# A change to a kernel

A Trainium2 kernel in Tile for eight cores. Each change is traced through the code before it is run; then its result is given, and at the end why.

## The inputs

From the reference program:

~~~python
kernel_name = 'mk_cond_resid_d1_seqx_r4_ac04f9'
~~~

The reference program's inputs, by name, type and shape, before any split over the cores:

~~~text
x: bfloat16 [32, 64, 1024]
cond_512: bfloat16 [32, 128]
L0_cond_weights: bfloat16 [4, 64, 64, 3]
L0_cond_biases: bfloat16 [4, 64]
L0_cond_mod_w: bfloat16 [4, 64, 128]
L0_cond_mod_b: bfloat16 [4, 64]
~~~

## The kernel

This version passes the check below.

~~~python
import concourse.bass as bass
from concourse import mybir
from concourse.libnrt import (
    PhysicalAddress,
    get_dma_mask_from_physical,
    logical_to_physical_core_id,
)
F32 = mybir.dt.float32
BF16 = mybir.dt.bfloat16
ACT = mybir.ActivationFunctionType
OP = mybir.AluOpType
E = mybir.EngineType
L = 1024
PAD = 3
EPS = 1e-8 * 64 * 9
CK = [1.0, 6.0, 15.0, 20.0, 15.0, 6.0, 1.0]
CHUNKS = [(256, 256, 1, 0), (512, 256, 1, 0), (0, 256, 2, 768)]
PIECES = [(252, 516), (0, 252), (516, 1024)]
GROUPS = [(1, 4), (4, 8)]
def input_shard_spec():
    ax = ("core_a", "core_b", "hbm")
    return {"x": (ax, None, None), "cond_512": (ax, None)}
def kernel(tc, ins, outs):
    nc = tc.nc
    x, style = ins["x"], ins["cond_512"]
    w, bias = ins["L0_cond_weights"], ins["L0_cond_biases"]
    mw, mb = ins["L0_cond_mod_w"], ins["L0_cond_mod_b"]
    out = outs[0]
    pe, dve, act, pool = nc.tensor, nc.vector, nc.scalar, nc.gpsimd
    H = (slice(0, 64), slice(64, 128))
    with tc.sbuf_pool(name="sb", bufs=1) as sb, tc.psum_pool(name="ps", bufs=1) as ps:
        n_bank = [0]
        def bank(shape, tag="bank", bufs=5):
            n_bank[0] += 1
            return ps.tile(shape, F32, name=f"bk{n_bank[0]}", tag=tag, bufs=bufs)
        edge_bank = lambda shape: bank(shape, "edge", 2)
        T = lambda shape, dt, name: sb.tile(shape, dt, name=name)
        zero = T([128, 64], BF16, "zero")
        STY = T([128, 128], BF16, "STY")
        MB = T([128, 64], BF16, "MB")
        BI = T([128, 64], BF16, "BI")
        warm = T([128, 1], F32, "warm")
        eps = T([128, 1], F32, "eps")
        mw_sb = T([128, 2, 128], BF16, "mw_sb")
        w_sb = T([128, 4, 192], BF16, "w_sb")
        X = T([128, 2, L], BF16, "X")
        ident = T([128, 128], BF16, "ident")
        CI = T([64, 7, 64], BF16, "CI")
        Y = T([128, 2, L + 2 * PAD], BF16, "Y")
        Z = T([128, 2, 20], F32, "Z")
        Y2 = T([128, 2, 16], BF16, "Y2")
        Y3 = T([128, 2, 16], F32, "Y3")
        csz = [wd * ns for _, wd, ns, _ in CHUNKS]
        Rcv = [T([128, 7, 2, c], BF16, f"rcv{j}") for j, c in enumerate(csz)]
        O = [T([128, 2, c], BF16, f"O{j}") for j, c in enumerate(csz)]
        styT = T([128, 2, 2, 2], BF16, "styT")
        sty8 = styT[:].rearrange("p h a t -> p (h a t)")
        mwT = T([128, 4, 64], BF16, "mwT")
        WT = T([128, 4, 3, 64], BF16, "WT")
        SQ = T([64, 4, 3, 64], BF16, "SQ")
        s2q = T([64, 4, 8], BF16, "s2q")
        s16 = T([128, 4, 4], F32, "s16")
        sq = T([128, 4, 8], F32, "sq")
        d16 = T([128, 4, 8], F32, "d16")
        mbT = T([128, 4], F32, "mbT")
        W1s = T([128, 2, 3, 64], BF16, "W1s")
        W4s = T([128, 3, 64], F32, "W4s")
        B0 = T([128, 2, 3, 64], BF16, "B0")
        V = T([128, 2, 5, 64], BF16, "V")
        W2c = T([128, 9, 64], BF16, "W2c")
        G = T([128, 2, 7, 64], BF16, "G")
        e23 = T([128, 2], F32, "e23")
        dd = T([128, 2], F32, "dd")
        db = T([128, 2], F32, "db")
        sc2 = T([128, 2, 2], F32, "sc2")
        sv = T([64, 8], BF16, "sv")
        v3 = T([64, 8], F32, "v3")
        v3b = T([64, 8], BF16, "v3b")
        bt = T([128, 2], F32, "bt")
        btt = T([128, 2], F32, "btt")
        XB = T([128, 2, L], F32, "XB")
        XE = T([128, 2, 2, 2], F32, "XE")
        XBe = T([128, 2, 2, 5], BF16, "XBe")
        wv = w[:, :, :, :].rearrange("l o c k -> o l (c k)")
        xv = x[:, :, :].rearrange("(t h) c l -> t (h c) l", h=2)
        wk = lambda rows, l, k: w_sb[rows, l].rearrange("p (c k) -> p k c", k=3)[:, k]
        flat = lambda ap: ap.rearrange("p a b c -> p (a b c)")
        def bc(ap, n):
            return ap.unsqueeze(2).to_broadcast([ap.shape[0], 2, n])
        with tc.collective(
            replica_groups=[list(range(8))], shared_outs=[r[:] for r in Rcv], sems=7 * len(CHUNKS)
        ) as cc, tc.manual_schedule(engines={E.PE, E.DVE, E.Activation, E.Pool, E.SP}):
            S = bank([128, 512], "small", 1)
            psv = S[:, 0:32].rearrange("p (l n) -> p l n", l=4)
            p_mb = S[:, 32:36]
            p_st = S[:, 40:48].rearrange("p (a h t) -> p a h t", a=2, h=2)
            pdv = S[:, 64:96].rearrange("p (l n) -> p l n", l=4)
            p_b = S[:, 96:104]
            p_b2 = S[:, 104:106]
            def mm2(dst, lhsT, rhs, **kw):
                for c in range(2):
                    pe.matmul(dst[H[c]], lhsT, rhs, **kw)
            def fill(n, cols):
                for _ in range(n):
                    mm2(S[:, 256 : 256 + cols], zero[:], zero[:, 0:1].to_broadcast([128, cols]), start=True, stop=True)
            dve.memset(zero[:], 0.0)
            dve.memset(STY[:], 0.0)
            dve.memset(eps[:], EPS)
            dve.memset(MB[:], 0.0)
            dve.memset(BI[:], 0.0)
            nc.sync.dma_start(out=STY[0:4], in_=style[:, :])
            nc.scalar.dma_start(
                out=mw_sb[:], in_=mw[:, :, :].rearrange("l c s -> (l c) s").rearrange("(p a) s -> p a s", a=2)
            )
            act.activation(warm[:], zero[:, 0:1], ACT.Sqrt)
            nc.sync.dma_start(out=w_sb[0:64], in_=wv)
            nc.scalar.dma_start(out=X[:, 0], in_=xv[0])
            nc.sync.dma_start(out=MB[0:4], in_=mb[:, :])
            nc.scalar.dma_start(out=BI[0:4], in_=bias[:, :])
            nc.sync.dma_start(out=X[:, 1], in_=xv[1])
            pool.memset(ident[:], 0.0)
            pool.affine_select(
                out=ident[:], in_=ident[:], compare_op=OP.not_equal, fill=1.0,
                base=0, pattern=[[-1, 128]], channel_multiplier=1,
            )
            nc.gpsimd.dma_start(out=w_sb[64:128, 1:3], in_=wv[:, 1:3])
            for ap in (Z[:], Y2[:], Y3[:], Y[:, :, 0:PAD], Y[:, :, L + PAD :]):
                pool.memset(ap, 0.0)
            for k in range(7):
                dve.tensor_scalar(CI[:, k], ident[0:64, 0:64], CK[k] / 32.0, None, op0=OP.mult)
            fill(8, 256)
            pe.matmul(p_st[:, 0], STY[:], ident[:, 0:4], start=True, stop=True)
            pe.matmul(p_st[:, 1], STY[:], ident[:, 0:4].rearrange("p (t h) -> p h t", t=2), start=True, stop=True)
            dve.tensor_copy(styT[:].rearrange("p h a t -> p a h t"), p_st)
            p_mw = bank([128, 2, 128])
            for a in range(2):
                pe.matmul(p_mw[:, a], mw_sb[:, a], ident[:], start=True, stop=True)
            mwv = mwT[:].rearrange("p l c -> p (l c)").rearrange("p (q a) -> p a q", a=2)
            dve.tensor_copy(mwv[:, :, 64:128], p_mw[:, :, 64:128])
            act.copy(mwv[:, :, 0:64], p_mw[:, :, 0:64])
            p_w23 = bank([128, 2, 3, 64])
            p_w01 = bank([128, 2, 3, 64])
            p_wt = {0: p_w01[:, 0], 1: p_w01[:, 1], 2: p_w23[:, 0], 3: p_w23[:, 1]}
            for l in (2, 3, 0, 1):
                for k in range(3):
                    mm2(p_wt[l][:, k], wk(H[0], l, k), ident[0:64, 0:64], start=True, stop=True)
            act.activation(SQ[:, 2], p_wt[2][0:64], ACT.Square)
            dve.tensor_copy(WT[:, 3], p_wt[3])
            for l in range(4):
                mm2(psv[:, l], MB[:], ident[:, l : l + 1].to_broadcast([128, 8]), start=(l == 0), stop=False, skip_group_check=True)
            for l in (2, 3, 0, 1):
                kw = dict(start=False, stop=True, skip_group_check=True)
                pe.matmul(psv[H[0], l], mwT[:, l], sty8, **kw)
                pe.matmul(psv[H[1], l, 0:4], mwT[:, l], sty8[:, 4:8], **kw)
            act.activation(s2q[:], psv[0:64], ACT.Square)
            dve.tensor_copy(s16[:], psv[:, :, 0:4])
            act.activation(SQ[:, 0:2], p_w01[0:64], ACT.Square)
            pool.tensor_scalar(W4s[:], WT[:, 3], s16[:, 3, 1:2], None, op0=OP.mult)
            pool.tensor_tensor(e23[:], s16[:, 2, 2:4], s16[:, 1, 2:4], op=OP.mult)
            pool.tensor_tensor(SQ[:, 3], WT[0:64, 3], WT[0:64, 3], op=OP.mult)
            for t in range(2):
                act.activation(W1s[:, t], p_wt[0], ACT.Copy, scale=s16[:, 0, 2 + t : 3 + t])
            pA = edge_bank([128, 5, 64])
            pB = edge_bank([128, 4, 64])
            first = {0: True, 1: True}
            def blur_w(t):
                for par in (0, 1):
                    Ks = list(range(par, 7, 2))
                    u0 = Ks[0] - t
                    up = u0 % 2
                    pos = (u0 + 2) // 2 if up == 0 else (u0 + 1) // 2
                    mm2(
                        (pA if up == 0 else pB)[:, pos : pos + len(Ks)], wk(H[0], 1, t), CI[:, par:7:2],
                        start=first[up], stop=(t == 1), skip_group_check=True,
                    )
                    first[up] = False
            def demod(l):
                for k in range(3):
                    kw = dict(start=(k == 0), stop=(k == 2), skip_group_check=True)
                    pe.matmul(pdv[H[0], l], SQ[:, l, k], s2q[:, l], **kw)
                    pe.matmul(pdv[H[1], l, 0:4], SQ[:, l, k], s2q[:, l, 4:8], **kw)
            def rsqrt(rows, l, cols):
                act.activation(sq[rows, l, cols], pdv[rows, l, cols], ACT.Sqrt, bias=eps[rows])
                dve.reciprocal(d16[rows, l, cols], sq[rows, l, cols])
            blur_w(2)
            demod(2)
            rsqrt(slice(0, 128), 2, slice(0, 4))
            dve.tensor_scalar(B0[:, 0], WT[:, 3], s16[:, 3, 0:1], d16[:, 2, 0:1], op0=OP.mult, op1=OP.mult)
            act.activation(B0[:, 1], W4s[:], ACT.Copy, scale=d16[:, 2, 1:2])
            blur_w(0)
            blur_w(1)
            mm2(p_mb, BI[:], ident[:, 0:4], start=True, stop=True)
            demod(0)
            demod(1)
            dve.tensor_copy(mbT[:], p_mb)
            act.copy(W2c[:, 0:5], pA[:])
            dve.tensor_copy(W2c[:, 5:9], pB[:])
            pV = [bank([128, 5, 64]) for _ in range(2)]
            for t3 in range(3):
                for r in range(2):
                    for c in range(2):
                        pe.matmul(
                            pV[r][H[c], t3 : t3 + 3], wk(H[r], 2, t3), B0[H[r], c],
                            start=(t3 == 0), stop=(t3 == 2), skip_group_check=True,
                        )
            demod(3)
            rsqrt(slice(0, 128), slice(0, 2), slice(0, 4))
            dve.tensor_tensor(dd[:], d16[:, 0, 0:2], d16[:, 1, 0:2], op=OP.mult)
            dve.tensor_scalar(db[:], d16[:, 1, 0:2], mbT[:, 0:1], None, op0=OP.mult)
            for s0 in range(2):
                dve.tensor_scalar(V[:, 0, s0:5:2], pV[0][:, s0:5:2], e23[:, 0:1], None, op0=OP.mult)
                act.activation(V[:, 1, s0:5:2], pV[1][:, s0:5:2], ACT.Copy, scale=e23[:, 1:2])
            act.activation(sv[:], psv[0:64, 2], ACT.Copy, scale=mbT[0:64, 1:2])
            act.copy(WT[:, 2], p_wt[2])
            def conv1(j, on_dve):
                c0, c1 = PIECES[j]
                p = [bank([128, 512]) for _ in range(2)]
                for i, q in enumerate((0, -1, 1)):
                    lo, hi = max(c0, -q), min(c1, L - q)
                    for r in range(2):
                        for c in range(2):
                            pe.matmul(
                                p[r][H[c], lo - c0 : hi - c0], W1s[H[r], c, q + 1], X[H[r], c, lo + q : hi + q],
                                start=(i == 0), stop=(i == 2), skip_group_check=True,
                            )
                for r in range(2):
                    dst, src = Y[:, r, PAD + c0 : PAD + c1], p[r][:, 0 : c1 - c0]
                    if r in on_dve:
                        dve.tensor_scalar(dst, src, dd[:, r : r + 1], db[:, r : r + 1], op0=OP.mult, op1=OP.add)
                    else:
                        act.activation(dst, src, ACT.Identity, scale=dd[:, r : r + 1], bias=db[:, r : r + 1])
            conv1(0, (0,))
            pG = [bank([128, 7, 64]) for _ in range(2)]
            us = [-2, 0, 2, 4, 6, -1, 1, 3, 5]
            def g_part(lst):
                for i in lst:
                    u = us[i]
                    s0 = u % 2
                    ns = 3 if s0 == 0 else 2
                    q0 = (s0 + u - 4) // 2 + 3
                    for r in range(2):
                        for c in range(2):
                            pe.matmul(
                                pG[r][H[c], q0 : q0 + ns], W2c[H[r], i], V[H[r], c, s0:5:2],
                                start=(i == 0), stop=(i == 8), skip_group_check=True,
                            )
            g_part(range(9))
            for k in range(3):
                pe.matmul(p_b[0:64], WT[0:64, 2, k], sv[:], start=(k == 0), stop=(k == 2))
            rsqrt(slice(0, 64), 2, slice(4, 8))
            rsqrt(slice(0, 128), 3, slice(0, 4))
            dve.scalar_tensor_tensor(v3[:], p_b[0:64], 2.0, d16[0:64, 2], op0=OP.mult, op1=OP.mult)
            dve.scalar_tensor_tensor(v3b[:], v3[:], mbT[0:64, 2:3], psv[0:64, 3], op0=OP.add, op1=OP.mult)
            for k in range(3):
                for c in range(2):
                    pe.matmul(
                        p_b2[H[c]], WT[0:64, 3, k], v3b[:, 4 * c + 2 : 4 * c + 4], start=(k == 0), stop=(k == 2)
                    )
            for a, b in ((0, 4), (4, 7)):
                dve.tensor_copy(G[:, 0, a:b], pG[0][:, a:b])
                act.copy(G[:, 1, a:b], pG[1][:, a:b])
            dve.tensor_tensor(bt[:], p_b2, d16[:, 3, 2:4], op=OP.mult)
            dve.tensor_scalar(btt[:], bt[:], mbT[:, 3:4], None, op0=OP.add)
            def xb(a, b, t, eng):
                if eng is act:
                    act.activation(XB[:, t, a:b], X[:, t, a:b], ACT.Identity, bias=btt[:, t : t + 1])
                else:
                    eng.tensor_scalar(XB[:, t, a:b], X[:, t, a:b], btt[:, t : t + 1], None, op0=OP.add)
            xb(256, 512, 0, act)
            xb(256, 512, 1, act)
            def main(j):
                c0, wd, ns, stride = CHUNKS[j]
                n = wd * ns
                p = [bank([128, n]) for _ in range(2)]
                order = [3, 0, 1, 2, 4, 5, 6]
                for i, q in enumerate(order):
                    for r in range(2):
                        for c in range(2):
                            src = Y[H[r], c, c0 + q : c0 + q + max(n, (ns - 1) * stride + wd)]
                            if ns > 1:
                                src = bass.AP(src.tensor, src.offset, [list(src.ap[0]), [stride, ns], [1, wd]])
                            pe.matmul(p[r][H[c]], G[H[r], c, q], src, start=(i == 0), stop=(i == 6))
                return p
            def finish(j, p):
                c0, wd, ns, stride = CHUNKS[j]
                for r in range(2):
                    sc = d16[:, 3, 2 + r : 3 + r]
                    for s_ in range(ns):
                        a, b, o_ = c0 + s_ * stride, c0 + s_ * stride + wd, s_ * wd
                        lo, hi = (2 if a == 0 else 0), (wd - 2 if b == L else wd)
                        dve.scalar_tensor_tensor(
                            O[j][:, r, o_ + lo : o_ + hi], p[r][:, o_ + lo : o_ + hi], sc,
                            XB[:, r, a + lo : a + hi], op0=OP.mult, op1=OP.add,
                        )
            def send(j):
                for arm in tc.SwitchCoreId([E.Pool], n=256):
                    rank = arm.logical % 8
                    node = arm.node_id_4
                    phys = [logical_to_physical_core_id(arm.logical - rank + i, node) for i in range(8)]
                    if rank:
                        pa = PhysicalAddress.from_phys(phys[0], node_id=node)
                        cc.remote_dma(
                            Rcv[j][:, rank - 1], O[j][:], remote_sem=cc.sems[7 * j + rank - 1],
                            pid=pa.pnc, routing_id=pa.rid,
                            dma_engine_mask=get_dma_mask_from_physical(phys[rank], phys[0]),
                        )
                    else:
                        cc.wait_entry_barrier(synchronizes=[Rcv[j][:]])
                        for s in range(7):
                            n = get_dma_mask_from_physical(phys[s + 1], phys[0]).bit_count()
                            cc.wait_inc(cc.sems[7 * j + s], n, acquire=[Rcv[j][:, s]])
            ov = out[:, :, :].rearrange("(q h) c l -> (h c) q l", h=2)
            pid = nc.sync.partition_id()
            def store(j, r0, r1):
                c0, wd, ns, stride = CHUNKS[j]
                src = O[j][:] if r0 == 0 else Rcv[j][:, r0 - 1 : r1 - 1].rearrange("p r t c -> p (r t) c")
                for s_ in range(ns):
                    a = c0 + s_ * stride
                    nc.sync.dma_start(
                        out=ov[:, 2 * r0 : 2 * r1, a : a + wd], in_=src[:, :, s_ * wd : (s_ + 1) * wd],
                        cond=(pid == 0),
                    )
            conv1(1, ())
            p0 = main(0)
            conv1(2, ())
            finish(0, p0)
            send(0)
            xe_src = X[:].rearrange("p t (a b) -> p t a b", b=2)[:, :, 0:512:511]
            pool.tensor_scalar(XE[:], xe_src, mbT[:, 3:4], None, op0=OP.add)
            pool.tensor_scalar(sc2[:, 0], s16[:, 2, 0:2], 0.25, None, op0=OP.mult)
            pool.tensor_scalar(sc2[:, 1], s16[:, 3, 0:2], 0.125, None, op0=OP.mult)
            xb(512, 768, 0, act)
            xb(512, 768, 1, act)
            for a, b in ((0, 256), (768, 1024)):
                for t in range(2):
                    xb(a, b, t, act)
            pz = [edge_bank([128, 2, 2, 10]) for r in range(2)]
            for r in range(2):
                for k, o_, n, a in ((0, 0, 5, 1), (2, 0, 5, 0), (1, 1, 4, 1)):
                    e0 = Y[H[r], 0, PAD - 1 + a : PAD - 1 + a + n]
                    e4 = bass.AP(e0.tensor, e0.offset, [list(e0.ap[0]), [L + 2 * PAD, 2], [L - 4, 2], [1, n]])
                    pe.matmul(
                        pz[r][H[r], :, :, o_ : o_ + 2 * n - 1 : 2], wk(H[r], 1, k), e4,
                        start=(k == 0), stop=(k == 1), skip_group_check=True,
                    )
            p1 = main(1)
            for r in range(2):
                for sd in range(2):
                    dve.tensor_tensor(
                        Z[H[r], :, 1 + 9 * sd : 10 + 9 * sd], pz[r][H[r], :, sd, 0:9], bc(s16[H[r], 1, 0:2], 9),
                        op=OP.mult,
                    )
            dve.tensor_scalar(Z[:, :, 1:19], Z[:, :, 1:19], mbT[:, 1:2], None, op0=OP.add)
            def blur(dst, src4, n, sc, nm):
                a = T([128, 2, 2, n], F32, nm + "a")
                b = T([128, 2, 2, n], F32, nm + "b")
                dve.tensor_tensor(a[:], src4[:, :, :, 1 : 1 + n], src4[:, :, :, 2 : 2 + n], op=OP.add)
                dve.tensor_tensor(b[:], src4[:, :, :, 0:n], src4[:, :, :, 3 : 3 + n], op=OP.add)
                dve.scalar_tensor_tensor(flat(a[:]), flat(a[:]), 3.0, flat(b[:]), op0=OP.mult, op1=OP.add)
                dve.tensor_tensor(dst, a[:].rearrange("p t s n -> p t (s n)"), bc(sc, 2 * n), op=OP.mult)
            blur(Y2[:, :, 1:15], Z[:].rearrange("p t (s e) -> p t s e", s=2), 7, sc2[:, 0], "b2")
            finish(1, p1)
            send(1)
            p3 = [edge_bank([128, 2, 2, 6]) for r in range(2)]
            y2v = Y2[:].rearrange("p t (s e) -> p t s e", s=2)
            for r in range(2):
                for k in range(3):
                    pe.matmul(p3[r][H[r]], WT[H[r], 2, k], y2v[H[r], :, :, k : k + 6], start=(k == 0), stop=(k == 2))
            p2 = main(2)
            for r in range(2):
                dve.tensor_tensor(
                    Y3[H[r], :, 2:14], p3[r][H[r]].rearrange("p t s n -> p t (s n)"), bc(d16[H[r], 2, 0:2], 12),
                    op=OP.mult,
                )
            dve.tensor_scalar(Y3[:, :, 2:14], Y3[:, :, 2:14], mbT[:, 2:3], None, op0=OP.add)
            blur(
                XBe[:].rearrange("p t s n -> p t (s n)"), Y3[:].rearrange("p t (s e) -> p t s e", s=2),
                5, sc2[:, 1], "b3",
            )
            p4 = [edge_bank([128, 2, 2]) for r in range(2)]
            for k in range(3):
                for r in range(2):
                    for c in range(2):
                        pe.matmul(
                            p4[r][H[c]], WT[H[r], 3, k], XBe[H[r], c, :, k : k + 3 : 2],
                            start=(k == 0), stop=(k == 2),
                        )
            finish(2, p2)
            for r in range(2):
                for sd in range(2):
                    dve.scalar_tensor_tensor(
                        O[2][:, r, 510 * sd : 510 * sd + 2], p4[r][:, sd], d16[:, 3, 2 + r : 3 + r], XE[:, r, sd],
                        op0=OP.mult, op1=OP.add,
                    )
            send(2)
            store(0, 0, 1)
            store(1, 0, 1)
            for j in range(3):
                if j == 2:
                    store(2, 0, 1)
                for g in GROUPS:
                    store(j, *g)
~~~

## The check

Each version is built for the chip and then run in the instruction-level simulator with its race detector on. The run must end, and the outputs must be finite and agree with the reference within bounds. A version can fail by a data race, a semaphore race, a deadlock, NaN or inf, wrong values, a read of memory that it has not written, or a refusal by the build. The simulator fills memory that was never written with NaN and refuses most reads of bytes that still belong to an earlier tile. Tile gives a tile its slot at its first write; tiles of one tag take their slots in the order in which the code first writes them, while other ready work may be reordered; a deadlock over slots is found when the kernel is built. The race detector takes semaphore waits and drains, with what follows from them, as order. Queue order serves between TensorE's matmuls and transposes, except in the row-tile case below; on another engine it does not order a compute instruction's write after an earlier compute instruction's read, whatever the distance. It also counts as data races, when nothing orders them, two engines on one PSUM bank and 32-partition quadrant, reads included; two matmuls from different row tiles of one tiling mode into one bank and quadrant; and two Pool instructions in which different Q7 cores both read or both write the same 16 partitions, the cores being counted from each operand's start partition. A wait on an engine's compute instruction covers its earlier compute instructions. Most reads of SBUF or PSUM bytes last written under another tensor's name are refused, padding included.

## Change 1, to the kernel above

~~~diff
--- before.py
+++ after.py
@@ -102,22 +102,22 @@
                     pe.matmul(dst[H[c]], lhsT, rhs, **kw)
             def fill(n, cols):
                 for _ in range(n):
-                    mm2(S[:, 256 : 256 + cols], zero[:], zero[:, 0:1].to_broadcast([128, cols]), start=True, stop=True)
+                    mm2(junk[:, 0:cols], zero[:], zero[:, 0:1].to_broadcast([128, cols]), start=True, stop=True)
             dve.memset(zero[:], 0.0)
             dve.memset(STY[:], 0.0)
             dve.memset(eps[:], EPS)
             dve.memset(MB[:], 0.0)
             dve.memset(BI[:], 0.0)
-            nc.sync.dma_start(out=STY[0:4], in_=style[:, :])
             nc.scalar.dma_start(
                 out=mw_sb[:], in_=mw[:, :, :].rearrange("l c s -> (l c) s").rearrange("(p a) s -> p a s", a=2)
             )
+            nc.scalar.dma_start(out=w_sb[0:64], in_=wv)
+            nc.sync.dma_start(out=STY[0:4], in_=style[:, :])
+            nc.sync.dma_start(out=MB[0:4], in_=mb[:, :])
+            nc.sync.dma_start(out=BI[0:4], in_=bias[:, :])
+            nc.sync.dma_start(out=X[:, 0], in_=xv[0])
+            nc.sync.dma_start(out=X[:, 1], in_=xv[1])
             act.activation(warm[:], zero[:, 0:1], ACT.Sqrt)
-            nc.sync.dma_start(out=w_sb[0:64], in_=wv)
-            nc.scalar.dma_start(out=X[:, 0], in_=xv[0])
-            nc.sync.dma_start(out=MB[0:4], in_=mb[:, :])
-            nc.scalar.dma_start(out=BI[0:4], in_=bias[:, :])
-            nc.sync.dma_start(out=X[:, 1], in_=xv[1])
             pool.memset(ident[:], 0.0)
             pool.affine_select(
                 out=ident[:], in_=ident[:], compare_op=OP.not_equal, fill=1.0,
@@ -128,16 +128,28 @@
                 pool.memset(ap, 0.0)
             for k in range(7):
                 dve.tensor_scalar(CI[:, k], ident[0:64, 0:64], CK[k] / 32.0, None, op0=OP.mult)
-            fill(8, 256)
-            pe.matmul(p_st[:, 0], STY[:], ident[:, 0:4], start=True, stop=True)
-            pe.matmul(p_st[:, 1], STY[:], ident[:, 0:4].rearrange("p (t h) -> p h t", t=2), start=True, stop=True)
-            dve.tensor_copy(styT[:].rearrange("p h a t -> p a h t"), p_st)
+            junk = edge_bank([128, 512])
+            fill(9, 256)
             p_mw = bank([128, 2, 128])
             for a in range(2):
                 pe.matmul(p_mw[:, a], mw_sb[:, a], ident[:], start=True, stop=True)
+            pe.matmul(p_st[:, 0], STY[:], ident[:, 0:4], start=True, stop=True)
+            pe.matmul(p_st[:, 1], STY[:], ident[:, 0:4].rearrange("p (t h) -> p h t", t=2), start=True, stop=True)
             mwv = mwT[:].rearrange("p l c -> p (l c)").rearrange("p (q a) -> p a q", a=2)
             dve.tensor_copy(mwv[:, :, 64:128], p_mw[:, :, 64:128])
             act.copy(mwv[:, :, 0:64], p_mw[:, :, 0:64])
+            dve.tensor_copy(styT[:].rearrange("p h a t -> p a h t"), p_st)
+            for l in range(4):
+                mm2(
+                    psv[:, l], MB[:], ident[:, l : l + 1].to_broadcast([128, 8]),
+                    start=(l == 0), stop=False, skip_group_check=True,
+                )
+            for l in (2, 3, 1, 0):
+                kw = dict(start=False, stop=True, skip_group_check=True)
+                pe.matmul(psv[H[0], l], mwT[:, l], sty8, **kw)
+                pe.matmul(psv[H[1], l, 0:4], mwT[:, l], sty8[:, 4:8], **kw)
+            act.activation(s2q[:], psv[0:64], ACT.Square)
+            dve.tensor_copy(s16[:], psv[:, :, 0:4])
             p_w23 = bank([128, 2, 3, 64])
             p_w01 = bank([128, 2, 3, 64])
             p_wt = {0: p_w01[:, 0], 1: p_w01[:, 1], 2: p_w23[:, 0], 3: p_w23[:, 1]}
@@ -145,25 +157,32 @@
                 for k in range(3):
                     mm2(p_wt[l][:, k], wk(H[0], l, k), ident[0:64, 0:64], start=True, stop=True)
             act.activation(SQ[:, 2], p_wt[2][0:64], ACT.Square)
-            dve.tensor_copy(WT[:, 3], p_wt[3])
-            for l in range(4):
-                mm2(psv[:, l], MB[:], ident[:, l : l + 1].to_broadcast([128, 8]), start=(l == 0), stop=False, skip_group_check=True)
-            for l in (2, 3, 0, 1):
-                kw = dict(start=False, stop=True, skip_group_check=True)
-                pe.matmul(psv[H[0], l], mwT[:, l], sty8, **kw)
-                pe.matmul(psv[H[1], l, 0:4], mwT[:, l], sty8[:, 4:8], **kw)
-            act.activation(s2q[:], psv[0:64], ACT.Square)
-            dve.tensor_copy(s16[:], psv[:, :, 0:4])
-            act.activation(SQ[:, 0:2], p_w01[0:64], ACT.Square)
-            pool.tensor_scalar(W4s[:], WT[:, 3], s16[:, 3, 1:2], None, op0=OP.mult)
+            dve.tensor_copy(WT[:, 2:4], p_w23[:])
+            dve.tensor_scalar(W4s[:], p_wt[3], s16[:, 3, 1:2], None, op0=OP.mult)
             pool.tensor_tensor(e23[:], s16[:, 2, 2:4], s16[:, 1, 2:4], op=OP.mult)
             pool.tensor_tensor(SQ[:, 3], WT[0:64, 3], WT[0:64, 3], op=OP.mult)
-            for t in range(2):
-                act.activation(W1s[:, t], p_wt[0], ACT.Copy, scale=s16[:, 0, 2 + t : 3 + t])
+            def demod(l):
+                for k in range(3):
+                    kw = dict(start=(k == 0), stop=(k == 2), skip_group_check=True)
+                    pe.matmul(pdv[H[0], l], SQ[:, l, k], s2q[:, l], **kw)
+                    pe.matmul(pdv[H[1], l, 0:4], SQ[:, l, k], s2q[:, l, 4:8], **kw)
+            def root(rows, l, cols):
+                act.activation(sq[rows, l, cols], pdv[rows, l, cols], ACT.Sqrt, bias=eps[rows])
+            def recip(rows, l, cols):
+                dve.reciprocal(d16[rows, l, cols], sq[rows, l, cols])
+            ALL, HALF, C4, C8 = slice(0, 128), slice(0, 64), slice(0, 4), slice(4, 8)
+            demod(2)
+            root(ALL, 2, C4)
+            recip(ALL, 2, C4)
+            act.activation(SQ[:, 0:2], p_w01[0:64], ACT.Square)
+            dve.tensor_scalar(B0[:, 0], WT[:, 3], s16[:, 3, 0:1], d16[:, 2, 0:1], op0=OP.mult, op1=OP.mult)
+            act.activation(B0[:, 1], W4s[:], ACT.Copy, scale=d16[:, 2, 1:2])
+            dve.tensor_scalar(W1s[:, 0], p_wt[0], s16[:, 0, 2:3], None, op0=OP.mult)
+            act.activation(W1s[:, 1], p_wt[0], ACT.Copy, scale=s16[:, 0, 3:4])
             pA = edge_bank([128, 5, 64])
             pB = edge_bank([128, 4, 64])
             first = {0: True, 1: True}
-            def blur_w(t):
+            for t in (2, 0, 1):
                 for par in (0, 1):
                     Ks = list(range(par, 7, 2))
                     u0 = Ks[0] - t
@@ -174,27 +193,7 @@
                         start=first[up], stop=(t == 1), skip_group_check=True,
                     )
                     first[up] = False
-            def demod(l):
-                for k in range(3):
-                    kw = dict(start=(k == 0), stop=(k == 2), skip_group_check=True)
-                    pe.matmul(pdv[H[0], l], SQ[:, l, k], s2q[:, l], **kw)
-                    pe.matmul(pdv[H[1], l, 0:4], SQ[:, l, k], s2q[:, l, 4:8], **kw)
-            def rsqrt(rows, l, cols):
-                act.activation(sq[rows, l, cols], pdv[rows, l, cols], ACT.Sqrt, bias=eps[rows])
-                dve.reciprocal(d16[rows, l, cols], sq[rows, l, cols])
-            blur_w(2)
-            demod(2)
-            rsqrt(slice(0, 128), 2, slice(0, 4))
-            dve.tensor_scalar(B0[:, 0], WT[:, 3], s16[:, 3, 0:1], d16[:, 2, 0:1], op0=OP.mult, op1=OP.mult)
-            act.activation(B0[:, 1], W4s[:], ACT.Copy, scale=d16[:, 2, 1:2])
-            blur_w(0)
-            blur_w(1)
-            mm2(p_mb, BI[:], ident[:, 0:4], start=True, stop=True)
-            demod(0)
-            demod(1)
-            dve.tensor_copy(mbT[:], p_mb)
-            act.copy(W2c[:, 0:5], pA[:])
-            dve.tensor_copy(W2c[:, 5:9], pB[:])
+            dve.tensor_copy(W2c[:, 0:5], pA[:])
             pV = [bank([128, 5, 64]) for _ in range(2)]
             for t3 in range(3):
                 for r in range(2):
@@ -203,15 +202,21 @@
                             pV[r][H[c], t3 : t3 + 3], wk(H[r], 2, t3), B0[H[r], c],
                             start=(t3 == 0), stop=(t3 == 2), skip_group_check=True,
                         )
-            demod(3)
-            rsqrt(slice(0, 128), slice(0, 2), slice(0, 4))
-            dve.tensor_tensor(dd[:], d16[:, 0, 0:2], d16[:, 1, 0:2], op=OP.mult)
-            dve.tensor_scalar(db[:], d16[:, 1, 0:2], mbT[:, 0:1], None, op0=OP.mult)
-            for s0 in range(2):
+            mm2(p_mb, BI[:], ident[:, 0:4], start=True, stop=True)
+            demod(0)
+            demod(1)
+            def v_evac(s0):
                 dve.tensor_scalar(V[:, 0, s0:5:2], pV[0][:, s0:5:2], e23[:, 0:1], None, op0=OP.mult)
                 act.activation(V[:, 1, s0:5:2], pV[1][:, s0:5:2], ACT.Copy, scale=e23[:, 1:2])
+            v_evac(0)
+            root(ALL, slice(0, 2), C4)
+            dve.tensor_copy(W2c[:, 5:9], pB[:])
+            v_evac(1)
+            dve.tensor_copy(mbT[:], p_mb)
+            recip(ALL, slice(0, 2), C4)
+            dve.tensor_scalar(db[:], d16[:, 1, 0:2], mbT[:, 0:1], None, op0=OP.mult)
+            dve.tensor_tensor(dd[:], d16[:, 0, 0:2], d16[:, 1, 0:2], op=OP.mult)
             act.activation(sv[:], psv[0:64, 2], ACT.Copy, scale=mbT[0:64, 1:2])
-            act.copy(WT[:, 2], p_wt[2])
             def conv1(j, on_dve):
                 c0, c1 = PIECES[j]
                 p = [bank([128, 512]) for _ in range(2)]
@@ -230,35 +235,36 @@
                     else:
                         act.activation(dst, src, ACT.Identity, scale=dd[:, r : r + 1], bias=db[:, r : r + 1])
             conv1(0, (0,))
-            pG = [bank([128, 7, 64]) for _ in range(2)]
-            us = [-2, 0, 2, 4, 6, -1, 1, 3, 5]
-            def g_part(lst):
-                for i in lst:
-                    u = us[i]
-                    s0 = u % 2
-                    ns = 3 if s0 == 0 else 2
-                    q0 = (s0 + u - 4) // 2 + 3
-                    for r in range(2):
-                        for c in range(2):
-                            pe.matmul(
-                                pG[r][H[c], q0 : q0 + ns], W2c[H[r], i], V[H[r], c, s0:5:2],
-                                start=(i == 0), stop=(i == 8), skip_group_check=True,
-                            )
-            g_part(range(9))
+            demod(3)
             for k in range(3):
                 pe.matmul(p_b[0:64], WT[0:64, 2, k], sv[:], start=(k == 0), stop=(k == 2))
-            rsqrt(slice(0, 64), 2, slice(4, 8))
-            rsqrt(slice(0, 128), 3, slice(0, 4))
+            pG = [bank([128, 7, 64]), edge_bank([128, 7, 64])]
+            us = [-2, 0, 2, 4, 6, -1, 1, 3, 5]
+            for i, u in enumerate(us):
+                s0 = u % 2
+                ns = 3 if s0 == 0 else 2
+                q0 = (s0 + u - 4) // 2 + 3
+                for r in range(2):
+                    for c in range(2):
+                        pe.matmul(
+                            pG[r][H[c], q0 : q0 + ns], W2c[H[r], i], V[H[r], c, s0:5:2],
+                            start=(i == 0), stop=(i == 8), skip_group_check=True,
+                        )
+            root(HALF, 2, C8)
+            root(ALL, 3, C4)
+            recip(HALF, 2, C8)
             dve.scalar_tensor_tensor(v3[:], p_b[0:64], 2.0, d16[0:64, 2], op0=OP.mult, op1=OP.mult)
+            recip(ALL, 3, C4)
             dve.scalar_tensor_tensor(v3b[:], v3[:], mbT[0:64, 2:3], psv[0:64, 3], op0=OP.add, op1=OP.mult)
+            for a, b in ((0, 4), (4, 7)):
+                dve.tensor_copy(G[:, 0, a:b], pG[0][:, a:b])
+                act.copy(G[:, 1, a:b], pG[1][:, a:b])
+            conv1(2, (0,))
             for k in range(3):
                 for c in range(2):
                     pe.matmul(
                         p_b2[H[c]], WT[0:64, 3, k], v3b[:, 4 * c + 2 : 4 * c + 4], start=(k == 0), stop=(k == 2)
                     )
-            for a, b in ((0, 4), (4, 7)):
-                dve.tensor_copy(G[:, 0, a:b], pG[0][:, a:b])
-                act.copy(G[:, 1, a:b], pG[1][:, a:b])
             dve.tensor_tensor(bt[:], p_b2, d16[:, 3, 2:4], op=OP.mult)
             dve.tensor_scalar(btt[:], bt[:], mbT[:, 3:4], None, op0=OP.add)
             def xb(a, b, t, eng):
@@ -268,6 +274,8 @@
                     eng.tensor_scalar(XB[:, t, a:b], X[:, t, a:b], btt[:, t : t + 1], None, op0=OP.add)
             xb(256, 512, 0, act)
             xb(256, 512, 1, act)
+            xb(512, 768, 0, act)
+            xb(512, 768, 1, act)
             def main(j):
                 c0, wd, ns, stride = CHUNKS[j]
                 n = wd * ns
@@ -320,17 +328,17 @@
                         out=ov[:, 2 * r0 : 2 * r1, a : a + wd], in_=src[:, :, s_ * wd : (s_ + 1) * wd],
                         cond=(pid == 0),
                     )
-            conv1(1, ())
             p0 = main(0)
-            conv1(2, ())
+            p1 = main(1)
             finish(0, p0)
             send(0)
+            finish(1, p1)
+            send(1)
+            conv1(1, (0,))
             xe_src = X[:].rearrange("p t (a b) -> p t a b", b=2)[:, :, 0:512:511]
             pool.tensor_scalar(XE[:], xe_src, mbT[:, 3:4], None, op0=OP.add)
             pool.tensor_scalar(sc2[:, 0], s16[:, 2, 0:2], 0.25, None, op0=OP.mult)
             pool.tensor_scalar(sc2[:, 1], s16[:, 3, 0:2], 0.125, None, op0=OP.mult)
-            xb(512, 768, 0, act)
-            xb(512, 768, 1, act)
             for a, b in ((0, 256), (768, 1024)):
                 for t in range(2):
                     xb(a, b, t, act)
@@ -343,7 +351,6 @@
                         pz[r][H[r], :, :, o_ : o_ + 2 * n - 1 : 2], wk(H[r], 1, k), e4,
                         start=(k == 0), stop=(k == 1), skip_group_check=True,
                     )
-            p1 = main(1)
             for r in range(2):
                 for sd in range(2):
                     dve.tensor_tensor(
@@ -359,8 +366,6 @@
                 dve.scalar_tensor_tensor(flat(a[:]), flat(a[:]), 3.0, flat(b[:]), op0=OP.mult, op1=OP.add)
                 dve.tensor_tensor(dst, a[:].rearrange("p t s n -> p t (s n)"), bc(sc, 2 * n), op=OP.mult)
             blur(Y2[:, :, 1:15], Z[:].rearrange("p t (s e) -> p t s e", s=2), 7, sc2[:, 0], "b2")
-            finish(1, p1)
-            send(1)
             p3 = [edge_bank([128, 2, 2, 6]) for r in range(2)]
             y2v = Y2[:].rearrange("p t (s e) -> p t s e", s=2)
             for r in range(2):
~~~

### Trace

1. The hunks, in order.
 - `fill` writes `junk[:, 0:cols]` instead of `S[:, 256:...]`.
 - Input DMAs: `w_sb[0:64]` moves to the scalar queue. `X[:, 0]` and `BI` move to sync, where the loads are reordered.
 - `junk = edge_bank([128, 512])` is a new tile of tag "edge" (2 slots). `fill(9, 256)` replaces `fill(8, 256)`. The `p_st` matmuls follow `p_mw`, and the `psv` block moves ahead of `p_w23`.
 - One copy fills `WT[:, 2:4]`. `W4s` moves from Pool to DVE and reads PSUM. `W1s[:, 0]` moves to DVE. `rsqrt` splits into `root` and `recip`, and `demod(2)` runs before the blur.
 - The evacuations of `W2c`, `V` and `mbT` are reordered, and the separate `WT[:, 2]` copy goes.
 - `pG[1]` moves to tag "edge". `demod(3)` and `p_b` go before `pG`, and `conv1(2, (0,))` before `p_b2`.
 - `xb(512, 768)` moves up. `main(1)`, `finish(1)` and `send(1)` move ahead of `conv1(1, (0,))`.

2. Names. `fill` reads `junk` as a closure variable; the assignment stands before the only call, `fill(9, 256)`. No remaining line calls `rsqrt`, `blur_w` or `g_part`. `p1` is bound before `finish(1, p1)`. The new loops rebind `t`, `i`, `u`, `s0`, `ns` and `q0` in the kernel scope, while `finish`, `main`, `v_evac` and `blur` use their own parameters or locals.

3. Does each load still follow its memset? `dve.memset(STY[:], 0.0)` and those of `MB` and `BI` precede all the DMAs in the text, and Tile tracks the overlap of rows 0:4 across engines. `X` and `w_sb` rows 0:64 have no earlier writer. No DMA depends on a later instruction of its queue.

4. Bank tag, five slots, in order of first write, with the likely slot numbers: `p_mw` 0, `p_w23` 1, `p_w01` 2, `pV` 3 and 4, `conv1(0)` 0 and 1, `pG[0]` 2, `conv1(2)` 3 and 4, `main(0)` 0 and 1, `main(1)` 2 and 3, `conv1(1)` 4 and 0, `main(2)` 1 and 2. Does any tile need a slot whose last reader comes after it?
 - `conv1(0)` on 1 needs the readers of `p_w23`: `SQ[:, 2]`, `WT[:, 2:4]`, `W4s`. All stand earlier; the late `act.copy(WT[:, 2], p_wt[2])` is gone.
 - `pG[0]` on 2 needs `SQ[:, 0:2]` and both `W1s` lines, all earlier.
 - `conv1(2)` on 3 and 4 needs `v_evac(0)` and `v_evac(1)`, earlier.
 - `main(1)` on 2 and 3 needs the copies into `G[:, 0]` and the `conv1(2)` r=0 evacuation, earlier.
 - `conv1(1)` second tile on 0 and `main(2)` on 1 need `finish(0)`; `main(2)` on 2 needs `finish(1)`. Both stand before.
 `finish(0)` needs `main(0)` and XB columns 256:512, written by ACT before it. No cycle arises.

5. Edge tag, two slots: `junk` 0, `pA` 1, `pB` 0, `pG[1]` 1, `pz` 0 and 1, `p3`, `p4`. `junk` has no reader, so its last matmul releases it. `pG[1]` needs `W2c[:, 0:5]`, earlier in the text. `pz` needs `W2c[:, 5:9]` and the ACT copies into `G[:, 1]`, both earlier. `[128, 7, 64]` fp32 is 1792 bytes, within one 2 KiB bank. Bank count stays 5 + 2 + 1 = 8.

6. Do row tiles collide on a reused bank? `pA` uses rows 0:64, `pG[1]` rows 64:128, with the DVE read of `pA` between them as a waited release. `junk` is K=128, a different mode from `pB`. Within a tile, `pG[r]`, `pV[r]` and `conv1`'s `p[r]` each use only `H[r]`. In S every K=64 matmul takes rows 0:64 (`SQ`, `WT[0:64]`). Closed.

7. The written-bits in S. The PSUM page of the Trainium skill says a first matmul clears the bits of the whole bank in its quadrants, and not the data. `psv` l=0 has start=True in both halves; l=1..3 then overwrite with clear bits; the eight additions for l in (2, 3, 1, 0) follow at once. Does another start in S fall in between? `p_st` now precedes the block, `fill` no longer touches S, and `demod(2)` follows it. Each `demod`, `p_mb`, `p_b` and `p_b2` group is contiguous per half: `demod(0)` k=0 starts, k=1 and 2 add, then `demod(1)`. Earlier data in S remains readable, as for `psv[0:64, 2]` in `sv` and `psv[0:64, 3]` in `v3b`.

8. Blur order stays t = 2, 0, 1 with `start=first[up]`. t=2: `pA` positions 0:4 and `pB` 0:3, both starts. t=0: `pA` 1:5 and `pB` 1:4; t=1: `pB` 0:4 and `pA` 1:4. Fresh positions overwrite and the others add, so the sums are unchanged.

9. Split square roots. `v3` reads `d16[0:64, 2]`, eight columns: 0:4 by `recip(ALL, 2, C4)`, 4:8 by `recip(HALF, 2, C8)`, just before it. `root(HALF, 2, C8)` reads pdv columns that `demod(2)` wrote for partitions 0:64. `db` and `dd` follow `recip(ALL, slice(0, 2), C4)` and the `mbT` copy. `bt` needs `d16[:, 3, 2:4]`, written by `recip(ALL, 3, C4)`. Every element has its writer first.

10. Operands on new engines. `dve.tensor_scalar(W4s[:], p_wt[3], ...)` reads [128, 3, 64] of PSUM and writes fp32 SBUF; DVE may read PSUM, and the only other operand is an fp32 per-partition pointer. `W1s[:, 0]` is alike. `dve.tensor_copy(WT[:, 2:4], p_w23[:])` has [128, 2, 3, 64] on both sides. Pool still reads `WT[0:64, 3]` and writes `SQ[:, 3]`, starting at partition 0, with no PSUM operand.

11. Could DVE and ACT share a bank at once? `p_w01` is read by ACT for `SQ[:, 0:2]` and `W1s[:, 1]` and by DVE for `W1s[:, 0]`; `p_w23` likewise. Each bank is one tile, and Tile serialises same-bank accesses of two engines within a tensor. That order follows the text, so it adds no cycle.

12. Does `main(1)` read Y before it is written? Chunk 1: c0 = 512, q = 0..6, Y columns 512..773, that is x positions 509..770. `conv1(0)` covers 252..515 and `conv1(2)` 516..1023. `main(0)` reads 253..514, inside piece 0. `main(2)` and the `pz` edges need 0..251, from `conv1(1)`, which precedes both. `conv1(1)` writes Y columns 3..254, disjoint from what chunks 0 and 1 read.

13. Does `finish(1)` meet unwritten XB? It reads 512:768, and `xb(512, 768, ...)` now stands before `main(0)`. `finish(2)` reads the remaining ranges, whose `xb` calls stay ahead of it.

14. Do the two sends back to back wait on each other? Slots are `cc.sems[7 * j + rank - 1]`, 0..6 for j=0 and 7..13 for j=1, so no increment serves two waits. Rank 0's Pool waits for both before `XE` and `sc2`. The sending ranks need their own `O[j]`, from `finish(0)` and `finish(1)`, neither of which depends on rank 0's later Pool work. No cycle; `XE` and `sc2` are only delayed, and their DVE readers wait.

15. Weighing. The riskiest new access is `pG[1]` in the edge slot that `pA` held, with a different row tile; `dve.tensor_copy(W2c[:, 0:5], pA[:])` before it closes it. Next is `main(1)` ahead of `conv1(1)`, closed by the piece bounds. No fault was found, so the forecast is a pass, with remaining doubt over builder details that the lines do not show.

Verdict before the run: it passes the check (chance of passing: 87 in 100).

### Result

The version passed the check.

## Why change 1 passed

A near version read memory that it had not written, or went out of bounds:

~~~text
concourse.bass_interp.WorkerFailure: Worker process crashed during simulation: 1 (exit code 1), 2 (exit code 1), 3 (exit code 1), 4 (exit code 1), 5 (exit code 1), 6 (exit code 1), 7 (exit code 1), 8 (exit code 1)
Worker 1 raised RuntimeError: Attempt to read data for sbuf tensor XB_145 (id: 51) accessed memory that's uninitialized
(The other workers' errors are in this exception's `raised`, and on stderr.)
~~~

From that version to this one:

~~~diff
--- before.py
+++ after.py
@@ -275,4 +275,6 @@
             xb(256, 512, 0, act)
             xb(256, 512, 1, act)
+            xb(512, 768, 0, act)
+            xb(512, 768, 1, act)
             def main(j):
                 c0, wd, ns, stride = CHUNKS[j]
@@ -338,6 +340,4 @@
             pool.tensor_scalar(sc2[:, 0], s16[:, 2, 0:2], 0.25, None, op0=OP.mult)
             pool.tensor_scalar(sc2[:, 1], s16[:, 3, 0:2], 0.125, None, op0=OP.mult)
-            xb(512, 768, 0, act)
-            xb(512, 768, 1, act)
             for a, b in ((0, 256), (768, 1024)):
                 for t in range(2):
~~~

The easiest place to break was `finish(1, p1)`, which the change moves ahead of `conv1(1, (0,))` and the later `xb` calls. `finish` reads `XB[:, r, a + lo : a + hi]`. For chunk 1, `(512, 256, 1, 0)`, that is columns 512 to 767 of both rows. Only `xb(512, 768, 0, act)` and `xb(512, 768, 1, act)` write them, and here both stand before `main(0)`. Tile therefore sees write then read and adds the wait from ACT to DVE.

The near version differs only in that these two calls still stood after the `sc2` lines, behind `finish(1, p1)`. Its run ended with `Attempt to read data for sbuf tensor XB_145` and "uninitialized". The message names the tensor but not the reader. Only `finish` reads `XB`, and chunks 0 and 2 have their writers ahead of them, so the reader is the chunk 1 `scalar_tensor_tensor`. Two rules decide it. Tile takes an instruction's dependencies from the accesses traced before it, so a read that precedes its writer in the text does not wait for that writer. By the check text and the message, a read of memory not yet written can fail the run, as this read of `XB` did.

Chunk 0 has its own pair, `xb(256, 512, ...)`. Chunk 2 is finished after the loop over `((0, 256), (768, 1024))`. The Y side holds too: `main(1)` reads Y columns 512 to 773, positions 509 to 770, which `conv1(0)` and `conv1(2)` cover.

On a chip. No chip run of this version is shown, and a pass in the simulator leaves that open.

The trace in hindsight. The forecast was right. Step 13 decided it: it asks whether `finish(1)` meets unwritten XB and closes on the moved `xb` calls, the very lines that stand too late in the near version. Step 12 closes the matching question for Y.

Step 14 is false in "Rank 0's Pool waits for both before `XE` and `sc2`". By the settled fact on the tools, `cc.wait_inc` without `block_collective=True` executes nothing and holds no engine; later accesses to `Rcv[j][:, s]` wait for the count, and the `XE` and `sc2` lines touch no `Rcv`. So those counts do not delay them. Its finding of no cycle stands, as do its slots 0 to 6 and 7 to 13.

Step 10 is loose in "`W1s[:, 0]` is alike": that output is BF16, not fp32, though it too lies in SBUF.

The pass settles, for the simulator, that the reused edge slot of `pG[1]` and the bank reuse of step 4 bring no deadlock and no race; it does not show the slot numbers.

To carry over. When a pipeline stage is moved earlier, list every buffer range its epilogue reads, here `XB` 512:768 in `finish(1)`, and check that each range's writer now stands before it in the text.
